# A change to a kernel

A Trainium2 kernel in raw Bass for eight cores. Each change is traced through the code before it is run; then its result is given, and at the end why.

## The inputs

From the reference program:

~~~python
kernel_name = 'mk_dlrm_tower_d1_rec_r8_9e8cac'
~~~

The reference program's inputs, by name, type and shape, before any split over the cores:

~~~text
dense_ctx: float32 [2048, 16]
ids: int32 [2048, 40]
tbl_0: float32 [12500, 32]
tbl_1: float32 [125000, 32]
tbl_2: float32 [12500, 32]
tbl_3: float32 [1250, 32]
tbl_4: float32 [125000, 32]
tbl_5: float32 [1250, 32]
tbl_6: float32 [1000, 32]
tbl_7: float32 [1250, 32]
tbl_8: float32 [1000, 32]
tbl_9: float32 [1250, 32]
tbl_10: float32 [1000, 32]
tbl_11: float32 [1000, 32]
tbl_12: float32 [1000, 32]
tbl_13: float32 [125000, 32]
tbl_14: float32 [125000, 32]
tbl_15: float32 [1000, 32]
tbl_16: float32 [12500, 32]
tbl_17: float32 [12500, 32]
tbl_18: float32 [1250, 32]
tbl_19: float32 [1000, 32]
tbl_20: float32 [12500, 32]
tbl_21: float32 [1000, 32]
tbl_22: float32 [1000, 32]
tbl_23: float32 [1000, 32]
tbl_24: float32 [125000, 32]
tbl_25: float32 [1000, 32]
tbl_26: float32 [12500, 32]
tbl_27: float32 [12500, 32]
tbl_28: float32 [125000, 32]
tbl_29: float32 [12500, 32]
tbl_30: float32 [12500, 32]
tbl_31: float32 [1000, 32]
tbl_32: float32 [1250, 32]
tbl_33: float32 [1000, 32]
tbl_34: float32 [12500, 32]
tbl_35: float32 [12500, 32]
tbl_36: float32 [1000, 32]
tbl_37: float32 [1000, 32]
tbl_38: float32 [12500, 32]
tbl_39: float32 [1000, 32]
W_top1: float32 [32, 512]
b_top1: float32 [512]
W_top2: float32 [512, 256]
b_top2: float32 [256]
W_top3: float32 [256, 1]
L0_rec_W: float32 [780, 32, 32]
L0_rec_dense_w: float32 [780, 16]
L0_rec_dense_b: float32 [16]
L0_rec_gamma: float32 [16]
L0_rec_beta: float32 [16]
~~~

## The kernel

This version passes the check below.

~~~python
from contextlib import ExitStack
import concourse.bass as bass
from concourse import mybir
F32 = mybir.dt.float32
F32R = mybir.dt.float32r
I32 = mybir.dt.int32
U16 = mybir.dt.uint16
ALU = mybir.AluOpType
ACT = mybir.ActivationFunctionType
CORES = 8
P = 128
BATCH = 2048
NB = BATCH // CORES
BT = NB // P
FIELDS = 40
E = 32
D = 16
LN_EPS = 0.001
HID1, HID2 = 512, 256
M1, M2 = HID1 // P, HID2 // P
CF = P // E
CHUNKS = FIELDS // CF
ALONE_WITH = {0: None, 2: None, 4: 2, 6: None, 8: 6}
BATCHES = [((0, 0),)]
for _J in range(1, CHUNKS):
    _slots = [(I, _J) for I in range(_J + 1)]
    if _J % 2 == 0:
        _slots.pop()
        if ALONE_WITH[_J] is not None:
            _slots += [(ALONE_WITH[_J], ALONE_WITH[_J]), (_J, _J)]
    BATCHES += [tuple(_slots[n:n + 2]) for n in range(0, len(_slots), 2)]
OPS = [[(r, I, J) for r in rs for I, J in slots if CF * I + r < CF * J + CF - 1] for slots in BATCHES for rs in ((0, 1), (2, 3))]
NO, N_BATCH = len(OPS), len(BATCHES)
FIRST_BATCH = [min(b for b in range(N_BATCH) if BATCHES[b][-1][1] == J) for J in range(CHUNKS)]
UNIT0 = [sum(len(us) for us in OPS[:o]) for o in range(NO)]
NU = sum(len(us) for us in OPS)
W_BLOCK0 = [J * (J + 1) // 2 for J in range(CHUNKS + 1)]
T_RING, PROD_RING, RED_LAG = 3, 6, 2
def tile_of(o, n):
    return (n + len(OPS[o - 1]) * (o % 2)) % CF
TILE_UNITS = [[UNIT0[o] + n for o in range(NO) for n in range(len(OPS[o])) if tile_of(o, n) == tile]
              for tile in range(CF)]
HOT_FIELDS = [6, 8, 10, 11, 12, 15, 19, 21, 22, 23, 25, 31, 33, 36, 37, 39, 3, 5, 7, 9]
GATHER_FIELDS = [f for f in range(FIELDS) if f not in HOT_FIELDS]
HOT_CHUNKS = (0, 1, 2, 4, 6)
GATHER_CHUNKS = (3, 5, 7, 8, 9)
HOT_K = {0: 8, 1: 8, 2: 8, 4: 8, 6: 10}
ONES = [(J, k) for J in HOT_CHUNKS for k in range(HOT_K[J])]
ONES_RING = 14
DVE_BEFORE = {
    (0, 0): 0, (0, 1): 0, (0, 2): 0, (0, 3): 0, (0, 4): 0, (0, 5): 0,
    (1, 0): 0, (1, 1): 0, (1, 2): 0, (1, 3): 0, (1, 4): 0, (1, 5): 0, (1, 6): 0,
    (2, 0): 2, (2, 1): 2, (2, 2): 2, (2, 3): 2, (2, 4): 2, (2, 5): 2,
    (4, 0): 4, (4, 2): 6, (4, 4): 7,
    (6, 0): 15, (6, 4): 17, (6, 8): 19,
}
ACT_ONES = [q for q, block in enumerate(ONES) if block not in DVE_BEFORE]
ROW_BLOCKS = max(HOT_K.values())
_FIELDS_OF = {J: (HOT_FIELDS[CF * HOT_CHUNKS.index(J):] if J in HOT_CHUNKS else GATHER_FIELDS[CF * GATHER_CHUNKS.index(J):])[:CF]
              for J in range(CHUNKS)}
ORDER = [f for J in range(CHUNKS) for f in _FIELDS_OF[J]]
TBL0 = {J: sum(CF * HOT_K[i] for i in HOT_CHUNKS if i < J) for J in HOT_CHUNKS}
TBL_BLOCKS = sum(CF * HOT_K[i] for i in HOT_CHUNKS)
W_CHUNKS = [0, 3, 5, 7, 8, CHUNKS]
W_PARTS = [(W_BLOCK0[a], W_BLOCK0[b]) for a, b in zip(W_CHUNKS, W_CHUNKS[1:])]
DW_CHUNKS = [0, 4, 6, 8, CHUNKS]
DW_PARTS = [(UNIT0[2 * FIRST_BATCH[a]], UNIT0[2 * FIRST_BATCH[b]] if b < CHUNKS else NU)
            for a, b in zip(DW_CHUNKS, DW_CHUNKS[1:])]
LOADS = [
    ('ids', 0), ('table', 0), ('ids', 1), ('w', 0), ('table', 1), ('ids', 2), ('table', 2), ('dw', 0), ('ident', 0),
    ('ids', 4), ('w', 1), ('gathered', 3), ('table', 4), ('ids', 6), ('dw', 1), ('w', 2),
    ('gathered', 5), ('table', 6), ('dw', 2), ('w', 3), ('gathered', 7), ('w', 4), ('dw', 3), ('const', 0),
]
ACT_COPIES = {2: 0, 4: 1}
PIECES = {b: [] for b in range(-1, N_BATCH)}
PIECES[-1] = [('pick', ONES.index((0, k))) for k in range(HOT_K[0])]
for _J in range(1, CHUNKS):
    _first, _count = FIRST_BATCH[_J - 1], FIRST_BATCH[_J] - FIRST_BATCH[_J - 1]
    if _J in GATHER_CHUNKS:
        PIECES[FIRST_BATCH[_J] - 1].append(('rows', _J))
    else:
        for _k in range(HOT_K[_J]):
            PIECES[_first + _k * _count // HOT_K[_J]].append(('pick', ONES.index((_J, _k))))
WARM_START, WARM_STATS, WARM_NORM = 22, 4, 3
def dlrm_tower(nc, dram, y_out):
    with ExitStack() as stack:
        def sb(name, shape, dt=F32):
            return stack.enter_context(nc.sbuf_tensor(name, shape, dt))
        def psum(name, shape):
            return stack.enter_context(nc.psum_tensor(name, shape, F32))
        def sem(name):
            return stack.enter_context(nc.semaphore(name))
        t_ps = psum("t_ps", [P, T_RING, 2, 2, NB])
        h_ps = psum("h_ps", [P, 512])
        plain_ps = psum("plain_ps", [P, 2, NB])
        w = sb("w", [P, W_BLOCK0[CHUNKS], P])
        dw = sb("dw", [P, NU * D])
        n_idx = len(GATHER_FIELDS) * BT
        idx = sb("idx", [P, n_idx + 2 * ROW_BLOCKS], I32)
        row_no = idx[:, n_idx:].bitcast(F32).rearrange("p (s k) -> p s k", s=2)
        x_rows = sb("x_rows", [P, len(GATHER_CHUNKS), BT, P])
        hot_ids = sb("hot_ids", [P, len(HOT_CHUNKS), CF * NB], U16)
        hot_tbl = sb("hot_tbl", [P, TBL_BLOCKS, E])
        hot_ones = sb("hot_ones", [P, ONES_RING, CF, NB])
        one = sb("one", [P, 1])
        x_cols = sb("x_cols", [P, CHUNKS, NB])
        prod = sb("prod", [P, PROD_RING, CF, NB])
        ident = sb("ident", [P, P])
        warm = sb("warm", [P, NB], F32R)
        h_sb = sb("h_sb", [P, NB])
        sel_sb = sb("sel_sb", [P, D])
        sel_t = sb("sel_t", [D, P])
        centre = sb("centre", [D, P])
        sel_c = sb("sel_c", [P, P])
        stats = sb("stats", [P, BT, 6])
        mv = sb("mv", [P, BT, 2])
        eps = sb("eps", [P, 1])
        std = sb("std", [P, BT])
        inv = sb("inv", [P, BT])
        no_use, no_use2 = sb("no_use", [P, 1]), sb("no_use2", [P, 1])
        gamma_sb = sb("gamma_sb", [P, 1])
        cat_t = sb("cat_t", [P, NB])
        y_sb = sb("y_sb", [1, NB])
        b1_sb = sb("b1_sb", [P, M1])
        spare = hot_ones[:].rearrange("p q c b -> p (q c b)")
        a1 = spare[:, 0:M1 * NB].rearrange("p (m b) -> p m b", m=M1)
        a2 = spare[:, M1 * NB:(M1 + M2) * NB].rearrange("p (m b) -> p m b", m=M2)
        scaled, normed = [spare[:, (M1 + M2 + n) * NB:(M1 + M2 + n + 1) * NB] for n in (0, 1)]
        w2_sb = spare[:, 2048:2048 + M1 * HID2].rearrange("p (m h) -> p m h", m=M1)
        w1_sb = spare[:, 3072:3072 + P]
        b2_sb = sb("b2_sb", [P, M2])
        w3_sb = sb("w3_sb", [P, M2])
        s_ids = sem("s_ids")
        s_ident_in = sem("s_ident_in")
        s_dw = [sem(f"s_dw{n}") for n in range(len(DW_PARTS))]
        s_const = sem("s_const")
        s_hot_ids = {J: sem(f"s_hot_ids{J}") for J in HOT_CHUNKS}
        s_hot_tbl = {J: sem(f"s_hot_tbl{J}") for J in HOT_CHUNKS}
        s_ones_dve = sem("s_ones_dve")
        s_ones_act = sem("s_ones_act")
        s_far = sem("s_far")
        s_one = sem("s_one")
        s_sent = sem("s_sent")
        s_picked = sem("s_picked")
        s_w = [sem(f"s_w{n}") for n in range(len(W_PARTS))]
        s_x = {J: sem(f"s_x{J}") for J in GATHER_CHUNKS}
        s_warm = sem("s_warm")
        s_plain = sem("s_plain")
        s_cols_act = sem("s_cols_act")
        s_cols_dve = sem("s_cols_dve")
        s_t = sem("s_t")
        s_prod = sem("s_prod")
        s_red = sem("s_red")
        s_ones = sem("s_ones")
        s_h = sem("s_h")
        s_z = sem("s_z")
        s_eps = sem("s_eps")
        s_stats = sem("s_stats")
        s_var = sem("s_var")
        s_inv = sem("s_inv")
        s_centre = sem("s_centre")
        s_sel_c = sem("s_sel_c")
        s_centred = sem("s_centred")
        s_scaled = sem("s_scaled")
        s_inv_cols = sem("s_inv_cols")
        s_normed = sem("s_normed")
        s_std = sem("s_std")
        s_h1 = sem("s_h1")
        s_a1_act = sem("s_a1_act")
        s_a1_dve = sem("s_a1_dve")
        s_h2 = sem("s_h2")
        s_a2_act = sem("s_a2_act")
        s_a2_dve = sem("s_a2_dve")
        s_yps = sem("s_yps")
        s_y = sem("s_y")
        s_out = sem("s_out")
        CONSTS = [(sel_sb[:], "sel"), (sel_t[:], "sel_t"), (centre[:], "centre"), (gamma_sb[:], "gamma"),
                  (cat_t[:], "ctx_in"), (w1_sb, "w1"), (b1_sb[:], "b1"), (w2_sb, "w2"),
                  (b2_sb[:], "b2"), (w3_sb[:], "w3")]
        N_CONST = len(CONSTS)
        GATHERED = 16 * BT * CF
        def slots_of(o):
            n = len(OPS[o])
            if len(BATCHES[o // 2]) == 1:
                return t_ps[:, o % T_RING, 0:n, 0, :]
            return t_ps[:, o % T_RING].rearrange("p n s b -> p (n s) b")[:, 0:n, :]
        t_banks = t_ps[:].rearrange("p o n s b -> p (o n) (s b)")
        z_ps = plain_ps[:, 0, 0:BT * D].rearrange("p (t d) -> p t d", d=D)
        sel_c_ps = plain_ps[:, 1, 0:P]
        centred_ps = t_banks[:, 0, 0:NB]
        inv_ps = t_banks[:, 1, 0:NB]
        h1_ps = [t_banks[:, 2 + m, 0:NB] for m in range(M1)]
        h2_ps = [[t_banks[:, 0, 0:P], t_banks[:, 1, 0:P]], [h_ps[:, 0:P], plain_ps[:, 0, 0:P]]]
        y_ps = [t_banks[0:1, 2, 0:P], t_banks[0:1, 3, 0:P]]
        def wait_cols(engine, n):
            if n <= len(ACT_COPIES):
                engine.wait_ge(s_cols_act, n)
            else:
                engine.wait_ge(s_cols_dve, n - len(ACT_COPIES))
        block = stack.enter_context(nc.Block())
        def load(step, n):
            if step == 'ids':
                h = HOT_CHUNKS.index(n)
                nc.sync.dma_start(hot_ids[:, h, :], dram["hot_ids"][h]).then_inc(s_hot_ids[n], 16)
            elif step == 'gathered':
                nc.sync.wait_ge(s_x[n], GATHERED)
            elif step == 'ident':
                nc.sync.dma_start(ident[:, :], dram["ident"]).then_inc(s_ident_in, 16)
            elif step == 'table':
                b0, b1 = TBL0[n], TBL0[n] + CF * HOT_K[n]
                nc.sync.dma_start(hot_tbl[:, b0:b1, :].rearrange("p b e -> p (b e)"),
                                  dram["hot_tables"][:, b0 * E:b1 * E]).then_inc(s_hot_tbl[n], 16)
            elif step == 'w':
                g0, g1 = W_PARTS[n]
                nc.sync.dma_start(w[:, g0:g1, :].rearrange("p g c -> p (g c)"), dram["w"][:, g0 * P:g1 * P]).then_inc(s_w[n], 16)
            else:
                cols = slice(DW_PARTS[n][0] * D, DW_PARTS[n][1] * D)
                nc.sync.dma_start(dw[:, cols], dram["dw"][:, cols]).then_inc(s_dw[n], 16)
        @block.sync
        def _(sp):
            for step, n in LOADS:
                if step != 'const':
                    load(step, n)
                    continue
                sp.wait_ge(s_picked, len(ONES))
                for dst, src in CONSTS:
                    sp.dma_start(dst, dram[src]).then_inc(s_const, 16)
            sp.wait_ge(s_y, BT)
            sp.dma_start(y_out, y_sb[:, :]).then_inc(s_out, 16)
            sp.wait_ge(s_out, 16)
        @block.gpsimd
        def _(pool):
            pool.wait_ge(s_ids, 16)
            for n, J in enumerate(GATHER_CHUNKS):
                for t in range(BT):
                    for c in range(CF):
                        at = (n * BT + t) * CF + c
                        if at:
                            pool.wait_ge(s_sent, at)
                        pool.indirect_dma_start(
                            x_rows[:, n, t, E * c:E * c + E], None, dram[f"tbl_{ORDER[CF * J + c]}"],
                            bass.IndirectOffsetOnAxis(ap=idx[:, at:at + 1], axis=0), engine_sem=s_sent,
                        ).then_inc(s_x[J], 16)
        @block.scalar
        def _(act):
            def copy_y(t):
                act.wait_ge(s_yps, t + 1)
                nc.scalar.activation(y_sb[:, t * P:t * P + P], y_ps[t], ACT.Copy).then_inc(s_y, 1)
            nc.scalar.dma_start(idx[:, :], dram["ids_in"]).then_inc(s_ids, 16)
            act.wait_ge(s_one, 1)
            nc.scalar.activation(no_use[:, :], one[:, :], ACT.Abs)
            act.wait_ge(s_ids, 16)
            for made, q in enumerate(ACT_ONES):
                J, k = ONES[q]
                if made in ACT_COPIES:
                    chunk = ACT_COPIES[made]
                    act.wait_ge(s_picked, ONES.index((chunk, HOT_K[chunk] - 1)) + 1)
                    nc.scalar.activation(x_cols[:, chunk, :], plain_ps[:, 0, :], ACT.Copy).then_inc(s_cols_act, 1)
                if made == 0 or ONES[ACT_ONES[made - 1]][0] != J:
                    act.wait_ge(s_hot_ids[J], 16)
                if q >= ONES_RING:
                    act.wait_ge(s_picked, q + 1 - ONES_RING)
                block = hot_ones[:, q % ONES_RING].rearrange("p c b -> p (c b)")
                nc.scalar.activation(block, hot_ids[:, HOT_CHUNKS.index(J), :], ACT.Abs,
                                     bias=row_no[:, 1, k:k + 1]).then_inc(s_far, 1)
                act.wait_ge(s_far, made + 1)
                nc.scalar.activation(block, block, ACT.Relu, bias=one[:, 0:1], scale=-1.0).then_inc(s_ones_act, 1)
            act.wait_ge(s_const, 16 * N_CONST)
            act.wait_ge(s_eps, 1)
            nc.scalar.activation(no_use2[:, :], eps[:, :], ACT.Sqrt)
            act.wait_ge(s_centre, 1)
            nc.scalar.activation(sel_c[:, :], sel_c_ps, ACT.Copy).then_inc(s_sel_c, 1)
            act.wait_ge(s_red, NO)
            nc.scalar.activation(h_sb[:, :], h_ps[:, 0:NB], ACT.Copy).then_inc(s_h, 1)
            act.wait_ge(s_var, 1)
            nc.scalar.activation(std[:, :], mv[:, :, 1], ACT.Sqrt, bias=eps[:, :]).then_inc(s_std, 1)
            for m in range(0, M1, 2):
                act.wait_ge(s_h1, m + 1)
                nc.scalar.activation(a1[:, m, :], h1_ps[m], ACT.Relu, bias=b1_sb[:, m:m + 1]).then_inc(s_a1_act, 1)
            for t in range(BT):
                act.wait_ge(s_h2, M2 * t + 1)
                nc.scalar.activation(a2[:, 0, t * P:t * P + P], h2_ps[t][0], ACT.Relu,
                                     bias=b2_sb[:, 0:1]).then_inc(s_a2_act, 1)
                if t:
                    copy_y(t - 1)
            copy_y(BT - 1)
        @block.vector
        def _(dve):
            nc.vector.memset(one[:, :], 1.0).then_inc(s_one, 1)
            nc.vector.memset(warm[:, :].bitcast(F32), 1.0).then_inc(s_warm, 1)
            nc.vector.memset(h_ps[:, 0:NB], 1.0).then_inc(s_ones, 1)
            nc.vector.memset(eps[:, :], LN_EPS).then_inc(s_eps, 1)
            def ones(q):
                J, k = ONES[q]
                if k == 0:
                    dve.wait_ge(s_hot_ids[J], 16)
                if q >= ONES_RING:
                    dve.wait_ge(s_picked, q + 1 - ONES_RING)
                nc.vector.tensor_scalar(hot_ones[:, q % ONES_RING].rearrange("p c b -> p (c b)"),
                                        hot_ids[:, HOT_CHUNKS.index(J), :], row_no[:, 0, k:k + 1], None,
                                        ALU.is_equal).then_inc(s_ones_dve, 1)
            dve.wait_ge(s_ids, 16)
            for o, units in enumerate(OPS):
                n, J = len(units), units[-1][2]
                for block, before in DVE_BEFORE.items():
                    if before == o:
                        ones(ONES.index(block))
                if o == 2 * FIRST_BATCH[J]:
                    if J >= len(ACT_COPIES):
                        if J in GATHER_CHUNKS:
                            dve.wait_ge(s_plain, GATHER_CHUNKS.index(J) + 1)
                        else:
                            dve.wait_ge(s_picked, ONES.index((J, HOT_K[J] - 1)) + 1)
                        nc.vector.tensor_copy(x_cols[:, J, :], plain_ps[:, 0, :]).then_inc(s_cols_dve, 1)
                    wait_cols(dve, J + 1)
                dve.wait_ge(s_t, o + 1)
                if o >= PROD_RING:
                    dve.wait_ge(s_red, o + 1 - PROD_RING)
                if units[0][2] == J:
                    xj = x_cols[:, J, :].rearrange("p (u b) -> p u b", u=1).to_broadcast([P, n, NB])
                    nc.vector.tensor_tensor(prod[:, o % PROD_RING, 0:n, :], slots_of(o), xj, ALU.mult).then_inc(s_prod, 1)
                    continue
                other = units[0][2]
                for u in range(0, n, 2):
                    last = nc.vector.tensor_tensor(prod[:, o % PROD_RING, u:u + 2, :], slots_of(o)[:, u:u + 2, :],
                                                   x_cols[:, other:J + 1:J - other, :], ALU.mult)
                last.then_inc(s_prod, 1)
            dve.wait_ge(s_z, 1)
            for t in range(BT):
                last = nc.vector.bn_stats(stats[:, t, :], z_ps[:, t, :])
            last.then_inc(s_stats, 1)
            dve.wait_ge(s_stats, 1)
            for t in range(BT):
                last = nc.vector.bn_aggr(mv[:, t, :], stats[:, t, :])
            last.then_inc(s_var, 1)
            dve.wait_ge(s_const, 16 * N_CONST)
            dve.wait_ge(s_centred, 1)
            nc.vector.tensor_scalar(scaled, centred_ps, gamma_sb[:, 0:1], None, ALU.mult).then_inc(s_scaled, 1)
            dve.wait_ge(s_std, 1)
            nc.vector.reciprocal(inv[:, :], std[:, :]).then_inc(s_inv, 1)
            dve.wait_ge(s_scaled, 1)
            dve.wait_ge(s_inv_cols, 1)
            nc.vector.tensor_tensor(normed, inv_ps, scaled, ALU.mult).then_inc(s_normed, 1)
            for m in range(1, M1, 2):
                dve.wait_ge(s_h1, m + 1)
                nc.vector.tensor_scalar(a1[:, m, :], h1_ps[m], b1_sb[:, m:m + 1], 0.0, ALU.add, ALU.max).then_inc(s_a1_dve, 1)
            for t in range(BT):
                dve.wait_ge(s_h2, M2 * t + 2)
                nc.vector.tensor_scalar(a2[:, 1, t * P:t * P + P], h2_ps[t][1], b2_sb[:, 1:2], 0.0, ALU.add,
                                        ALU.max).then_inc(s_a2_dve, 1)
        @block.tensor
        def _(pe):
            def keep_up(n, spare):
                for _ in range(n):
                    nc.tensor.matmul(spare, warm[:, 0:P], warm[:, :], start=True, stop=True)
            def pick(q):
                J, k = ONES[q]
                if k == 0:
                    pe.wait_ge(s_hot_tbl[J], 16)
                    if J:
                        wait_cols(pe, J)
                if (J, k) in DVE_BEFORE:
                    pe.wait_ge(s_ones_dve, sum(block in DVE_BEFORE for block in ONES[:q + 1]))
                else:
                    pe.wait_ge(s_ones_act, ACT_ONES.index(q) + 1)
                for c in range(CF):
                    last = nc.tensor.matmul(plain_ps[E * c:E * c + E, 0, :], hot_tbl[:, TBL0[J] + c * HOT_K[J] + k, :],
                                            hot_ones[:, q % ONES_RING, c, :], start=(k == 0), stop=(k == HOT_K[J] - 1),
                                            tile_position=(0, E * c))
                last.then_inc(s_picked, 1)
            def rows(J):
                if J == GATHER_CHUNKS[0]:
                    pe.wait_ge(s_ident_in, 16)
                wait_cols(pe, J)
                pe.wait_ge(s_x[J], GATHERED)
                for t in range(BT):
                    last = nc.tensor.transpose(plain_ps[:, 0, t * P:t * P + P], x_rows[:, GATHER_CHUNKS.index(J), t, :],
                                               ident[:, :])
                last.then_inc(s_plain, 1)
            def interact(b):
                slots = BATCHES[b]
                J, newest = slots[-1][1], max(I for I, _ in slots)
                pair = (2 * b, 2 * b + 1)
                for n, (first, _) in enumerate(W_PARTS):
                    if b == FIRST_BATCH[J] and W_BLOCK0[J] == first:
                        pe.wait_ge(s_w[n], 16)
                wait_cols(pe, newest + 1)
                for slot, of in enumerate(slots):
                    for o in pair:
                        if slot == 0 and o >= T_RING:
                            pe.wait_ge(s_prod, o + 1 - T_RING)
                        for r in [r for r, I, J_of in OPS[o] if (I, J_of) == of]:
                            rows = slice(E * r, E * r + E)
                            last = nc.tensor.matmul(t_ps[:, o % T_RING, r % 2, slot, :], w[rows, W_BLOCK0[of[1]] + of[0], :],
                                                    x_cols[rows, of[0], :], start=True, stop=True, tile_position=(E * r, 0))
                        if slot == len(slots) - 1:
                            last.then_inc(s_t, 1)
            def reduce(o):
                pe.wait_ge(s_prod, o + 1)
                if o == 0:
                    pe.wait_ge(s_ones, 1)
                for part, (first, _) in enumerate(DW_PARTS):
                    if UNIT0[o] == first:
                        pe.wait_ge(s_dw[part], 16)
                for n in range(len(OPS[o])):
                    u, tile = UNIT0[o] + n, tile_of(o, n)
                    last = nc.tensor.matmul(h_ps[E * tile:E * tile + D, 0:NB], dw[:, u * D:u * D + D],
                                            prod[:, o % PROD_RING, n, :], start=(u == TILE_UNITS[tile][0]),
                                            stop=(u == TILE_UNITS[tile][-1]), tile_position=(0, E * tile))
                last.then_inc(s_red, 1)
            def pieces(b):
                for piece, n in PIECES[b]:
                    if piece == 'pick':
                        pick(n)
                    else:
                        rows(n)
            pe.wait_ge(s_warm, 1)
            keep_up(WARM_START, plain_ps[:, 1, :])
            for b in range(N_BATCH):
                if b == 0:
                    pieces(-1)
                interact(b)
                if b >= RED_LAG:
                    reduce(2 * (b - RED_LAG))
                    reduce(2 * (b - RED_LAG) + 1)
                pieces(b)
            pe.wait_ge(s_const, 16 * N_CONST)
            wait_cols(pe, CHUNKS)
            nc.tensor.matmul(sel_c_ps, sel_t[:, :], centre[:, :], start=True, stop=True).then_inc(s_centre, 1)
            for o in range(2 * (N_BATCH - RED_LAG), NO):
                reduce(o)
            def output(t):
                for m in range(M2):
                    pe.wait_ge(s_a2_dve if m else s_a2_act, t + 1)
                    last = nc.tensor.matmul(y_ps[t], w3_sb[:, m:m + 1], a2[:, m, t * P:t * P + P],
                                            start=(m == 0), stop=(m == M2 - 1))
                last.then_inc(s_yps, 1)
            def first_layer(m, values, start):
                rows = slice(2 * D * m, 2 * D * m + 2 * D)
                return nc.tensor.matmul(h1_ps[m], w1_sb[rows, :], values[rows, :], start=start, stop=not start,
                                        tile_position=(2 * D * m, 0))
            for m in range(M1):
                first_layer(m, cat_t, True)
            pe.wait_ge(s_sel_c, 1)
            pe.wait_ge(s_h, 1)
            for t in range(BT):
                last = nc.tensor.matmul(z_ps[:, t, :], h_sb[:, t * P:t * P + P], sel_sb[:, :], start=True, stop=True)
            last.then_inc(s_z, 1)
            nc.tensor.matmul(centred_ps, sel_c[:, :], h_sb[:, :], start=True, stop=True).then_inc(s_centred, 1)
            keep_up(WARM_STATS, h_ps[:, NB:2 * NB])
            pe.wait_ge(s_inv, 1)
            for t in range(BT):
                last = nc.tensor.matmul(inv_ps[:, t * P:t * P + P], inv[:, t:t + 1].to_broadcast([P, P]), ident[:, :],
                                        start=True, stop=True)
            last.then_inc(s_inv_cols, 1)
            keep_up(WARM_NORM, h_ps[:, NB:2 * NB])
            pe.wait_ge(s_normed, 1)
            for m in range(M1):
                first_layer(m, normed, False).then_inc(s_h1, 1)
            for t in range(BT):
                rows = slice(t * P, t * P + P)
                for q in range(M1):
                    if t == 0:
                        pe.wait_ge(s_a1_dve if q % 2 else s_a1_act, q // 2 + 1)
                    for m in range(M2):
                        last = nc.tensor.matmul(h2_ps[t][m], w2_sb[:, q, m * P:m * P + P], a1[:, q, rows],
                                                start=(q == 0), stop=(q == M1 - 1))
                        if q == M1 - 1:
                            last.then_inc(s_h2, 1)
                if t:
                    output(t - 1)
            output(BT - 1)
def kernel(**inputs):
    import numpy as np
    from concourse.bass_utils import run_bass_kernel_spmd
    nc = bass.Bass("TRN2", target_bir_lowering=False)
    x = {n: np.ascontiguousarray(a) for n, a in inputs.items()}
    assert all(x[f"tbl_{f}"].shape[0] <= P * HOT_K[J] for J in HOT_CHUNKS for f in _FIELDS_OF[J])
    ids = x["ids"][:, ORDER].reshape(CORES, BT, P, CHUNKS, CF)
    low = np.ascontiguousarray(ids).view(np.uint16)[..., 0::2]
    low = low.reshape(CORES, BT, P, CHUNKS, CF)
    hot_ids = low[:, :, :, list(HOT_CHUNKS)].transpose(0, 3, 4, 1, 2).reshape(CORES, len(HOT_CHUNKS), 1, CF * NB)
    hot_ids = np.repeat(hot_ids, P, axis=2)
    ids = ids[:, :, :, list(GATHER_CHUNKS)].transpose(0, 2, 3, 1, 4).reshape(CORES, P, len(GATHER_FIELDS) * BT)
    beta = np.broadcast_to(x["L0_rec_beta"].reshape(D, 1), (CORES, D, NB))
    ctx = np.tile(np.concatenate([beta, x["dense_ctx"].reshape(CORES, NB, D).transpose(0, 2, 1)], axis=1), (1, M1, 1))
    pair = {}
    for i in range(FIELDS):
        for j in range(i + 1, FIELDS):
            pair[i, j] = len(pair)
    w = np.zeros((CF, E, W_BLOCK0[CHUNKS], CF, E), np.float32)
    dw_units = np.zeros((CF, NU, D), np.float32)
    for o, units in enumerate(OPS):
        for n, (r, I, J) in enumerate(units):
            for c in range(CF):
                if CF * I + r < CF * J + c:
                    a, b = ORDER[CF * I + r], ORDER[CF * J + c]
                    p = pair[min(a, b), max(a, b)]
                    w[r, :, W_BLOCK0[J] + I, c] = x["L0_rec_W"][p] if a < b else x["L0_rec_W"][p].T
                    dw_units[c, UNIT0[o] + n] = x["L0_rec_dense_w"][p]
    dw = np.repeat(dw_units.reshape(CF, NU * D), E, axis=0)
    hot_tables = np.zeros((TBL_BLOCKS, P, E), np.float32)
    for J in HOT_CHUNKS:
        for c, f in enumerate(_FIELDS_OF[J]):
            rows = np.zeros((HOT_K[J] * P, E), np.float32)
            rows[:x[f"tbl_{f}"].shape[0]] = x[f"tbl_{f}"]
            b0 = TBL0[J] + c * HOT_K[J]
            hot_tables[b0:b0 + HOT_K[J]] = rows.reshape(HOT_K[J], P, E)
    hot_tables = hot_tables.transpose(1, 0, 2).reshape(P, TBL_BLOCKS * E)
    row_no = np.arange(P * ROW_BLOCKS, dtype=np.float32).reshape(ROW_BLOCKS, P).T
    row_no = np.ascontiguousarray(np.concatenate([row_no, -row_no], axis=1))
    sel = np.zeros((P, D), np.float32)
    for r in range(CF):
        sel[E * r:E * r + D] = np.eye(D, dtype=np.float32)
    sel[D] = x["L0_rec_dense_b"]
    centre, gamma = np.zeros((D, P), np.float32), np.zeros((P, 1), np.float32)
    for m in range(M1):
        centre[:, 2 * D * m:2 * D * m + D] = np.eye(D) - 1 / D
        gamma[2 * D * m:2 * D * m + D, 0] = x["L0_rec_gamma"].reshape(D)
    shared = {
        **{f"tbl_{f}": x[f"tbl_{f}"] for f in GATHER_FIELDS}, "hot_tables": hot_tables,
        "w": w.reshape(P, -1), "dw": dw, "sel": sel, "sel_t": sel.T, "centre": centre,
        "gamma": gamma,
        "w1": x["W_top1"].reshape(2 * D, M1, P).transpose(1, 0, 2).reshape(P, P), "b1": x["b_top1"].reshape(M1, P).T,
        "w2": x["W_top2"].reshape(M1, P, HID2).transpose(1, 0, 2), "b2": x["b_top2"].reshape(M2, P).T,
        "w3": x["W_top3"].reshape(M2, P).T, "ident": np.eye(P, dtype=np.float32),
    }
    shared = {n: np.ascontiguousarray(a) for n, a in shared.items()}
    by_core = [{**shared, "ids_in": np.ascontiguousarray(np.concatenate([ids[c], row_no.view(np.int32)], axis=1)),
                "hot_ids": np.ascontiguousarray(hot_ids[c]), "ctx_in": np.ascontiguousarray(ctx[c])}
               for c in range(CORES)]
    dram = {n: nc.dram_tensor(f"{n}_dram", a.shape, mybir.dt.from_np(a.dtype), kind="ExternalInput").ap()
            for n, a in by_core[0].items()}
    y = nc.dram_tensor("y", (1, NB), F32, kind="ExternalOutput").ap()
    dlrm_tower(nc, dram, y)
    r = run_bass_kernel_spmd(nc, [{f"{n}_dram": a for n, a in arrays.items()} for arrays in by_core],
                             core_ids=list(range(CORES)))
    return np.concatenate([r.results[c]["y"].reshape(NB, 1) for c in range(CORES)])
~~~

## The check

Each version is built for the chip and then run in the instruction-level simulator with its race detector on. The run must end, and the outputs must be finite and agree with the reference within bounds. A version can fail by a data race, a semaphore race, a deadlock, NaN or inf, wrong values, a read of memory that it has not written, or a refusal by the build. The simulator fills memory that was never written with NaN and refuses most reads of bytes that still belong to an earlier tile.

## Change 1, to the kernel above

~~~diff
--- before.py
+++ after.py
@@ -50,7 +50,7 @@
 DVE_BEFORE = {
     (0, 0): 0, (0, 1): 0, (0, 2): 0, (0, 3): 0, (0, 4): 0, (0, 5): 0,
     (1, 0): 0, (1, 1): 0, (1, 2): 0, (1, 3): 0, (1, 4): 0, (1, 5): 0, (1, 6): 0,
-    (2, 0): 2, (2, 1): 2, (2, 2): 2, (2, 3): 2, (2, 4): 2, (2, 5): 2,
+    (2, 0): 0, (2, 1): 0, (2, 2): 0, (2, 3): 0, (2, 4): 0, (2, 5): 0,
     (4, 0): 4, (4, 2): 6, (4, 4): 7,
     (6, 0): 15, (6, 4): 17, (6, 8): 19,
 }
@@ -67,21 +67,22 @@
 DW_PARTS = [(UNIT0[2 * FIRST_BATCH[a]], UNIT0[2 * FIRST_BATCH[b]] if b < CHUNKS else NU)
             for a, b in zip(DW_CHUNKS, DW_CHUNKS[1:])]
 LOADS = [
-    ('ids', 0), ('table', 0), ('ids', 1), ('w', 0), ('table', 1), ('ids', 2), ('table', 2), ('dw', 0), ('ident', 0),
+    ('ids', 0), ('table', 0), ('ids', 1), ('table', 1), ('w', 0), ('ids', 2), ('table', 2), ('dw', 0), ('ident', 0),
     ('ids', 4), ('w', 1), ('gathered', 3), ('table', 4), ('ids', 6), ('dw', 1), ('w', 2),
     ('gathered', 5), ('table', 6), ('dw', 2), ('w', 3), ('gathered', 7), ('w', 4), ('dw', 3), ('const', 0),
 ]
-ACT_COPIES = {2: 0, 4: 1}
+ACT_COPIES = {3: 0, 5: 1}
 PIECES = {b: [] for b in range(-1, N_BATCH)}
-PIECES[-1] = [('pick', ONES.index((0, k))) for k in range(HOT_K[0])]
-for _J in range(1, CHUNKS):
+PIECES[-1] = [('pick', ONES.index((J, k))) for J in (0, 1) for k in range(HOT_K[J])]
+PIECES[0] = [('pick', ONES.index((2, k))) for k in range(HOT_K[2])]
+for _J in range(3, CHUNKS):
     _first, _count = FIRST_BATCH[_J - 1], FIRST_BATCH[_J] - FIRST_BATCH[_J - 1]
     if _J in GATHER_CHUNKS:
         PIECES[FIRST_BATCH[_J] - 1].append(('rows', _J))
     else:
         for _k in range(HOT_K[_J]):
             PIECES[_first + _k * _count // HOT_K[_J]].append(('pick', ONES.index((_J, _k))))
-WARM_START, WARM_STATS, WARM_NORM = 22, 4, 3
+WARM_START, WARM_STATS, WARM_NORM = 30, 4, 3
 def dlrm_tower(nc, dram, y_out):
     with ExitStack() as stack:
         def sb(name, shape, dt=F32):
@@ -255,7 +256,7 @@
                 if made in ACT_COPIES:
                     chunk = ACT_COPIES[made]
                     act.wait_ge(s_picked, ONES.index((chunk, HOT_K[chunk] - 1)) + 1)
-                    nc.scalar.activation(x_cols[:, chunk, :], plain_ps[:, 0, :], ACT.Copy).then_inc(s_cols_act, 1)
+                    nc.scalar.activation(x_cols[:, chunk, :], plain_ps[:, chunk % 2, :], ACT.Copy).then_inc(s_cols_act, 1)
                 if made == 0 or ONES[ACT_ONES[made - 1]][0] != J:
                     act.wait_ge(s_hot_ids[J], 16)
                 if q >= ONES_RING:
@@ -311,7 +312,7 @@
                             dve.wait_ge(s_plain, GATHER_CHUNKS.index(J) + 1)
                         else:
                             dve.wait_ge(s_picked, ONES.index((J, HOT_K[J] - 1)) + 1)
-                        nc.vector.tensor_copy(x_cols[:, J, :], plain_ps[:, 0, :]).then_inc(s_cols_dve, 1)
+                        nc.vector.tensor_copy(x_cols[:, J, :], plain_ps[:, J % 2, :]).then_inc(s_cols_dve, 1)
                     wait_cols(dve, J + 1)
                 dve.wait_ge(s_t, o + 1)
                 if o >= PROD_RING:
@@ -357,24 +358,24 @@
                 J, k = ONES[q]
                 if k == 0:
                     pe.wait_ge(s_hot_tbl[J], 16)
-                    if J:
-                        wait_cols(pe, J)
+                    if J >= 2:
+                        wait_cols(pe, J - 1)
                 if (J, k) in DVE_BEFORE:
                     pe.wait_ge(s_ones_dve, sum(block in DVE_BEFORE for block in ONES[:q + 1]))
                 else:
                     pe.wait_ge(s_ones_act, ACT_ONES.index(q) + 1)
                 for c in range(CF):
-                    last = nc.tensor.matmul(plain_ps[E * c:E * c + E, 0, :], hot_tbl[:, TBL0[J] + c * HOT_K[J] + k, :],
+                    last = nc.tensor.matmul(plain_ps[E * c:E * c + E, J % 2, :], hot_tbl[:, TBL0[J] + c * HOT_K[J] + k, :],
                                             hot_ones[:, q % ONES_RING, c, :], start=(k == 0), stop=(k == HOT_K[J] - 1),
                                             tile_position=(0, E * c))
                 last.then_inc(s_picked, 1)
             def rows(J):
                 if J == GATHER_CHUNKS[0]:
                     pe.wait_ge(s_ident_in, 16)
-                wait_cols(pe, J)
+                wait_cols(pe, J - 1)
                 pe.wait_ge(s_x[J], GATHERED)
                 for t in range(BT):
-                    last = nc.tensor.transpose(plain_ps[:, 0, t * P:t * P + P], x_rows[:, GATHER_CHUNKS.index(J), t, :],
+                    last = nc.tensor.transpose(plain_ps[:, J % 2, t * P:t * P + P], x_rows[:, GATHER_CHUNKS.index(J), t, :],
                                                ident[:, :])
                 last.then_inc(s_plain, 1)
             def interact(b):
~~~

### Trace

1. The hunks in order:
 - `DVE_BEFORE`: the six chunk 2 entries move from 2 to 0, so VectorE makes those one-hot blocks before op 0 (`hot_ones`, `s_ones_dve`).
 - `LOADS`: `('table', 1)` goes ahead of `('w', 0)` on the sync queue.
 - `ACT_COPIES` becomes `{3: 0, 5: 1}`: the positions of ScalarE's two `x_cols` copies.
 - `PIECES[-1]` holds the picks of chunks 0 and 1, `PIECES[0]` those of chunk 2, and the loop starts at 3.
 - `WARM_START` goes from 22 to 30.
 - Both copies read `plain_ps[:, chunk % 2, :]` or `plain_ps[:, J % 2, :]`.
 - `pick` writes half `J % 2` and waits `wait_cols(pe, J - 1)` only for J >= 2.
 - `rows` writes half `J % 2` and waits `wait_cols(pe, J - 1)`.

2. Block numbering. `ONES` has q 0-7 for chunk 0, 8-15 for chunk 1, 16-23 for chunk 2, and 24 onward for chunk 4. `ACT_ONES` begins q 6, 7, 15, 22, 23, then (4,1) = 25. VectorE makes q 0-5, 8-14 and 16-21 before op 0.

3. Can the ring of 14 deadlock? VectorE at q = 14 waits `s_picked >= 1`, at q = 16 waits 3, and at q = 21 waits 8. ScalarE: q 6 and q 7 have no ring wait, q = 15 waits 2. At `made == 3` it copies chunk 0 after `s_picked >= 8`, then q = 22 waits 9 and q = 23 waits 10. TensorE picks 0-7 need `s_ones_dve` up to 6 and `s_ones_act` up to 2. Picks 8-14 need 7 to 13 on VectorE, and q = 15 needs `s_ones_act >= 3`. None of these depends on a later TensorE step, so 16 picks finish.

4. After those, `interact(0)` waits `wait_cols(pe, 1)`, which is `s_cols_act >= 1`, met by the copy at made 3. `pieces(0)` picks chunk 2: at k = 0 it again needs 1; q = 22 and 23 need `s_ones_act` 4 and 5, made before the copy at made 5. That copy waits `s_picked >= 16`, already met. `interact(1)` needs `s_cols_act >= 2`, then met. VectorE at op 2 waits the same. At op 4 (`2 * FIRST_BATCH[2]`, batch 2) it waits `s_picked >= 24` and copies chunk 2. No cycle appears.

5. Later chunks. `rows(3)` runs in `pieces(2)`; its wait is `wait_cols(pe, 2)`, so `s_cols_act >= 2`. Chunk 1 has then left half 1, so the bytes are free. `pick` for chunk 4 waits `wait_cols(pe, 3)`, `s_cols_dve >= 1`: chunk 2 has left half 0. Chunk 9 in half 1 is copied before `sel_c_ps` is written, because `wait_cols(pe, CHUNKS)` stands before that matmul. By bytes, every reuse of a half is ordered.

6. Do the `start` flags spoil the other half? `plain_ps` is `[P, 2, NB]` in fp32: 2 x 256 x 4 = 2048 bytes per partition. `t_ps` takes 3 x 2 x 2 x 256 x 4 = 12288 bytes, six banks, and `h_ps` one more; `plain_ps` is then exactly one bank. A `start=True` for chunk 1 clears written-bits over the whole bank in its quadrants, but not data. Chunk 0's accumulation ended at q = 7, and chunk 2's starts only after q = 15. TensorE groups are therefore never interleaved there, and no sum is lost.

7. Is one bank safe for two halves used by different engines? First case: `act.wait_ge(s_picked, 8)` releases ScalarE's read of `plain_ps[:, 0, :]`, all 128 partitions. TensorE after q = 7 goes to q = 8, J = 1, k = 0. Its waits are `s_hot_tbl[1]` and `s_ones_dve >= 7`; the condition `if J >= 2` skips any `wait_cols`. It writes `plain_ps[E * c:E * c + E, 1, :]` for c = 0..3, all quadrants. Nothing orders the copy of half 0 against the eight picks into half 1. Before the change, `wait_cols(pe, J)` gave `s_cols_act >= 1` here.

8. Could timing or another semaphore separate them? VectorE's q 8-13 need no ring wait and can be ready before q = 7 is picked. VectorE's q = 21 waits on TensorE, not on the ScalarE copy. ScalarE makes q = 15 before its copy, so even q = 15 does not wait for it. The first TensorE instruction ordered behind the copy is in `interact(0)`. All of chunk 1's picks are thus unordered with that read. The Trainium skill, "PSUM — Partial Sum Buffer", says a TensorE write and a ScalarE read in the same bank and quadrant at once raise a collision even on different columns, and that guarding must be by bank, not address. Disjoint halves do not help.

9. The same pattern recurs. Chunk 2's picks into half 0 wait only `s_cols_act >= 1`, while ScalarE's copy of chunk 1 from half 1 needs just `s_picked >= 16`. `rows(3)` writes half 1 with `s_cols_act >= 2`, while VectorE's copy of chunk 2 from half 0 at op 4 may run. `interact(2)` has newest I = 1, so it waits for nothing further.

10. Remaining items. The warm-up matmuls write half 1 earlier on TensorE's own queue, before any copy of the bank. `LOADS` keeps every load once, and the reordered `table` and `w` keep their own semaphores. The ring rule `q + 1 - ONES_RING` still protects the slots of `hot_ones`. New operands are fp32 PSUM slices within one bank; shapes are unchanged. No fault there.

11. Weighing: order by bytes, semaphore counts and values all hold, and no deadlock was found. The doubled buffer, however, lies inside one PSUM bank, and its purpose is exactly to overlap a TensorE write with a ScalarE or VectorE read. The first meeting is chunk 1's q = 8 onward against the chunk 0 copy, near the start. The forecast is a PSUM bank conflict reported as a data race. The doubt left is whether the detector looks at banks or only at bytes.

Verdict before the run: it fails with a data race (chance of passing: 12 in 100).

### Result

The version failed with a data race.

~~~text
PsumBankConflict: PSUM bank conflict (core 0): Activation READ(plain_ps) and the earlier PE WRITE(plain_ps) both use PSUM bank 7, partitions 0-31, and nothing orders them: the earlier instruction is PE instruction #71 and engine Activation is only synchronized with PE instructions through #62.
Prior Instruction I-655 :  PE Matmult out=[dt.float32@plain_ps_set+256:[[512, 32], [1, 256]]] in=[dt.float32@hot_ones_set+10240:[[14336, 128], [1, 256]], dt.float32@hot_tbl_set+1088:[[5376, 128], [1, 32]]] start_tensor_calc=False stop_tensor_calc=False tile_size=(128, 32) tile_position=(0, 0) 
Current Instruction I-224 : ACT Activation out=[dt.float32@x_cols_set:[[2560, 128], [1, 256]]] in=[dt.float32@plain_ps_set:[[512, 128], [1, 256]], 0, 1, 0] func=ActivationFunctionType.Copy  update:S[s_cols_act]++1
~~~

## Why change 1 failed

Another version passed the same check. Against the failing version:

~~~diff
--- before.py
+++ after.py
@@ -193,6 +193,8 @@
         h1_ps = [t_banks[:, 2 + m, 0:NB] for m in range(M1)]
         h2_ps = [[t_banks[:, 0, 0:P], t_banks[:, 1, 0:P]], [h_ps[:, 0:P], plain_ps[:, 0, 0:P]]]
         y_ps = [t_banks[0:1, 2, 0:P], t_banks[0:1, 3, 0:P]]
+        def picked_ps(J):
+            return t_ps[:, 2, 0, 0, :] if J == 1 else plain_ps[:, 0, :]
         def wait_cols(engine, n):
             if n <= len(ACT_COPIES):
                 engine.wait_ge(s_cols_act, n)
@@ -256,7 +258,7 @@
                 if made in ACT_COPIES:
                     chunk = ACT_COPIES[made]
                     act.wait_ge(s_picked, ONES.index((chunk, HOT_K[chunk] - 1)) + 1)
-                    nc.scalar.activation(x_cols[:, chunk, :], plain_ps[:, chunk % 2, :], ACT.Copy).then_inc(s_cols_act, 1)
+                    nc.scalar.activation(x_cols[:, chunk, :], picked_ps(chunk), ACT.Copy).then_inc(s_cols_act, 1)
                 if made == 0 or ONES[ACT_ONES[made - 1]][0] != J:
                     act.wait_ge(s_hot_ids[J], 16)
                 if q >= ONES_RING:
@@ -312,7 +314,7 @@
                             dve.wait_ge(s_plain, GATHER_CHUNKS.index(J) + 1)
                         else:
                             dve.wait_ge(s_picked, ONES.index((J, HOT_K[J] - 1)) + 1)
-                        nc.vector.tensor_copy(x_cols[:, J, :], plain_ps[:, J % 2, :]).then_inc(s_cols_dve, 1)
+                        nc.vector.tensor_copy(x_cols[:, J, :], plain_ps[:, 0, :]).then_inc(s_cols_dve, 1)
                     wait_cols(dve, J + 1)
                 dve.wait_ge(s_t, o + 1)
                 if o >= PROD_RING:
@@ -359,23 +361,23 @@
                 if k == 0:
                     pe.wait_ge(s_hot_tbl[J], 16)
                     if J >= 2:
-                        wait_cols(pe, J - 1)
+                        wait_cols(pe, 1 if J == 2 else J)
                 if (J, k) in DVE_BEFORE:
                     pe.wait_ge(s_ones_dve, sum(block in DVE_BEFORE for block in ONES[:q + 1]))
                 else:
                     pe.wait_ge(s_ones_act, ACT_ONES.index(q) + 1)
                 for c in range(CF):
-                    last = nc.tensor.matmul(plain_ps[E * c:E * c + E, J % 2, :], hot_tbl[:, TBL0[J] + c * HOT_K[J] + k, :],
+                    last = nc.tensor.matmul(picked_ps(J)[E * c:E * c + E, :], hot_tbl[:, TBL0[J] + c * HOT_K[J] + k, :],
                                             hot_ones[:, q % ONES_RING, c, :], start=(k == 0), stop=(k == HOT_K[J] - 1),
                                             tile_position=(0, E * c))
                 last.then_inc(s_picked, 1)
             def rows(J):
                 if J == GATHER_CHUNKS[0]:
                     pe.wait_ge(s_ident_in, 16)
-                wait_cols(pe, J - 1)
+                wait_cols(pe, J)
                 pe.wait_ge(s_x[J], GATHERED)
                 for t in range(BT):
-                    last = nc.tensor.transpose(plain_ps[:, J % 2, t * P:t * P + P], x_rows[:, GATHER_CHUNKS.index(J), t, :],
+                    last = nc.tensor.transpose(plain_ps[:, 0, t * P:t * P + P], x_rows[:, GATHER_CHUNKS.index(J), t, :],
                                                ident[:, :])
                 last.then_inc(s_plain, 1)
             def interact(b):
~~~

The buffer was doubled inside one PSUM bank. `plain_ps` is `[P, 2, NB]` in fp32, 2048 bytes per partition, so both halves are bank 7.

ScalarE's chunk 0 copy reads half 0 after `s_picked` reaches 8. TensorE goes straight on to chunk 1 in half 1, because `if J >= 2` drops the wait on `s_cols_act`.

The message fits. 30 warm-up matmuls plus 8 picks of 4 give #62, the last one ScalarE waited for. #71 is the first matmul of q = 10: `hot_ones` offset 10240 is slot 10, and table block 1088 / 32 = 34 is `TBL0[1]` 32 plus k = 2.

In the repair, `picked_ps(1)` moves chunk 1 to `t_ps[:, 2, 0, 0, :]`, bank 4. Its first later use, op 2 in `interact(1)`, waits for `s_cols_act` 2. Chunk 2 returns to bank 7 behind the chunk 0 copy. `wait_cols(pe, J)` guards later picks and transposes. This cures the fault, because each overlap now falls in a different bank or behind a wait.

The rule is the PSUM page's: guard by bank and quadrant, not by address. The message applies it. By that page a chip would be harmed: an actual overlap raises an error and colliding readers mostly get wrong data. Not run on a chip.

The trace in hindsight. The forecast was right. Step 7 decided it, with step 8 showing that no other semaphore orders the copy. The message names q = 10, inside the range of picks given there.

One phrase in step 9 is false: `interact(2)` "waits for nothing further". Ops 4 and 5 also wait for `s_prod` 2 and 3. Those cover only ops 0 to 2, ahead of VectorE's chunk 2 copy at op 4, so the finding stands.

The further conflicts in step 9 are absent from the passing version: chunk 1's copy reads bank 4 while chunk 2 fills bank 7, and `rows(3)` waits for chunk 2's copy. Step 11's doubt, banks or only bytes, is settled: the checker looks at banks.

To carry over. When a change double-buffers a PSUM tile by halves and loosens a wait, work out the bank of each half. If both share a bank and quadrant, the TensorE write and the other engine's read still have to be ordered, one behind the other.
